# A change to a kernel

A Trainium2 kernel in raw Bass. Each change is traced through the code before it is run; then its result is given, and at the end why.

## The inputs

The reference program's inputs, by name, type and shape:

~~~text
L0_attn_video: float32 [8, 512, 128]
L0_attn_Wq: float32 [128, 128]
L0_attn_bq: float32 [128]
L0_attn_Wk: float32 [128, 128]
L0_attn_bk: float32 [128]
L0_attn_Wv: float32 [128, 128]
L0_attn_bv: float32 [128]
L0_attn_Wo: float32 [128, 128]
L0_attn_bo: float32 [128]
L0_attn_proj: float32 [32, 8]
L0_attn_W1: float32 [512, 128]
L0_attn_b1: float32 [512]
L0_attn_W2: float32 [128, 512]
L0_attn_b2: float32 [128]
L0_attn_g2: float32 [128]
L0_attn_be2: float32 [128]
L0_attn_g3: float32 [128]
L0_attn_be3: float32 [128]
L0_ffn_gate_W: float32 [8, 128]
L0_ffn_gate_b: float32 [8]
L0_ffn_wi_W: float32 [512, 128]
L0_ffn_wi_b: float32 [512]
L0_ffn_wo_W: float32 [128, 512]
L0_ffn_wo_b: float32 [128]
L0_ffn_lora_A: float32 [8, 4, 128]
L0_ffn_lora_B: float32 [8, 512, 4]
L0_c: float32 [8, 128]
L0_wmod: float32 [128, 768]
L1_attn_wq: float32 [128, 1024]
L1_attn_wk: float32 [128, 1024]
L1_attn_wv: float32 [128, 1024]
L1_attn_wo: float32 [1024, 128]
L1_attn_W1: float32 [16, 64, 64]
L1_attn_b1: float32 [16, 1, 64]
L1_attn_theta: float32 [16, 64, 1]
L1_attn_theta_bias: float32 [16, 1, 1]
L1_attn_alpha: float32 [64]
L1_attn_gamma: float32 [16, 1, 64]
L1_attn_beta: float32 [16, 1, 64]
L1_ffn_W_r: float32 [128, 128]
L1_ffn_W_k: float32 [128, 128]
L1_ffn_W_v: float32 [128, 128]
L1_ffn_mu_r: float32 [128]
L1_ffn_mu_k: float32 [128]
L1_c: float32 [8, 128]
L1_wmod: float32 [128, 768]
~~~

## The kernel

This version passes the check below. Parts that the changes do not touch are left out, as marked.

~~~python
from contextlib import ExitStack
import numpy as np
import concourse.bass as bass
from concourse import mybir
F32 = mybir.dt.float32
BF16 = mybir.dt.bfloat16
ALU = mybir.AluOpType
ACT = mybir.ActivationFunctionType
AX = mybir.AxisListType.X
B, N, D = 8, 512, 128
PAIRS = B // 2
T = N // 128
H0, DH, M = 16, 8, 32
FEAT = H0 * M
G = FEAT // 128
FF = 512
NF = FF // 128
E, R = 8, 4
GA = E + E * R
H, HD, K = 16, 64, 64
NJ = N // K
HW = H * HD
HP = H // 2
HH = H // 2
HALF = HH * HD
C = HD + 1
EPS_K, LN_EPS, TTT_EPS = 1e-4, 1e-5, 1e-6
NORM = DH ** -0.25
ROOT_HD = 8.0
def views(spec):
    where, at = {}, 0
    for name, width in spec:
        where[name] = (at, width)
        at += width
    return where, at
PACKS = {
# ... lines 37 to 39 left out
    "compose": [("wqT", HP * D), ("wo", HP * D)],
    "attn": [("ident", 128), ("wq", D), ("wk", D), ("wv", D), ("half_square", H0), ("proj", FEAT)],
    "attn2": [("ctx_mask", 128), ("wo0", D), ("w1", FF), ("w2", NF * D)],
    "expert": [("gate_a", GA), ("wi", FF), ("wof", NF * D), ("lora_b", FF), ("first", E)],
# ... lines 44 to 47 left out
def shape_constants():
    head_of_dim = np.arange(D) // DH
    head_of_feat = np.arange(FEAT) // M
    same = (head_of_dim[:, None] == head_of_feat[None, :]).astype(np.float32)
    return {
        "ident": np.eye(128, dtype=np.float32),
        "proj_mask": same * np.float32(NORM),
        "ctx_mask": (np.arange(128)[:, None] % M // DH == np.arange(128)[None, :] // M).astype(np.float32),
        "half_square": (head_of_dim[:, None] == np.arange(H0)[None, :]).astype(np.float32) * np.float32(0.5 * NORM * NORM),
        "first": np.tile(np.arange(E, 0, -1, dtype=np.float32)[None, :], (128, 1)),
        "token_rate": np.tile(1.0 / np.arange(1, K + 1, dtype=np.float32), 2)[:, None].astype(np.float32),
    }
(LN1_STATS, LN1, QKV, Q_SHIFT, K_MAX, STABLE, K_SHIFT, K_FEATURES, CONTEXT, Q_FEATURES, ATTEND, ATTN_T, PROJECT, LN2, FF1, FF2,
 LN3, LN4, GATE, LORA, EXPERT1, EXPERT2, LN5, N_STEPS) = range(24)
(MIX_STATS, MIX_NORM, MIX_SHIFT, MIX_IN, MIX_OUT, N_MIX) = range(6)
SLOTS = 2 * NJ
FIRST_ORDER = "1010111010010110100101100101010111010100001010"
ROUND_ORDER = "rk1k0ls10navqsnzbcql0avzk0kbdlc1aedvz1wleb1wavqkyzcy0lfbcqdfkalevzdwnybeav0zokck01flbdq0qcwaeyvz1dqfblwo11kncayvze10dbqk1lfec1wy0wlyadvz1bf0ea0vkzoqwq1cly0bdckffeaqvzobdlkw10cavzlewbyyd0cavmz0bfdekqkl0fcqeawwvyzy1dofk0lfmq10eaw0vzb0qlcyd1mbo1ewcqya1vz0bcfdn1defwyewy1offm0o1m"
LAST_ORDER = "rkmslmavzbkclsavzkqbdqclkaevlzwydbaevwzkcbkcldqyfaevzmwqdlfbkayvzceoqbfldcwklavymzbecfdkqavzwelbdocqkwayvzlmdqfybaevwzfykceblodfkcwavqydzlbfeawvykqzcqbckledofawyvzqebldfwqceayvkzmbdwqcolfeyawkvdmzybfelwofcayvzqbcdfqemwoydewmyffmommmmm"
PER_TOKEN = {"v": SLOTS, "z": SLOTS, "w": SLOTS, "y": SLOTS, "0": N_STEPS, "1": N_STEPS, "r": 1, "s": 2, "k": SLOTS, "l": SLOTS, "a": SLOTS, "b": SLOTS, "c": SLOTS, "d": SLOTS,
             "q": SLOTS, "e": SLOTS, "f": SLOTS, "o": NJ, "m": 2 * N_MIX}
WARM = {
    "h2T1_0": 14, "umT1_0": 6, "h3T0_0": 4, "h3T1_0": 20, "fq11_0": 12, "o6_3": 8, "o7_3": 8,
}
def turns():
    taken = dict.fromkeys(PER_TOKEN, 0)
    for what in FIRST_ORDER + ROUND_ORDER.replace("n", "") + (PAIRS - 2) * ROUND_ORDER.replace("n", "m") + LAST_ORDER:
        pair, step = divmod(taken[what], PER_TOKEN[what])
        taken[what] += 1
        if pair < PAIRS:
            yield what, pair, step
    assert all(taken[what] >= PAIRS * n for what, n in PER_TOKEN.items()), taken
PER_BATCH = [f"ln{n}_{what}" for n in range(1, 6) for what in ("var", "std", "hat")]
PER_BATCH += ["k_max_ready", "k_stab_ready", "k_shifted", "k_exp", "q_exp", "x_layer0"]
PER_PAIR = [
    "x_moved", "dve_step", "rate_sig", "w_started",
    "w_ready", "z_squared", "z_var", "z_std", "scale_ready", "g_hat", "grad_base", "grad_ready", "k_scaled", "dw_done",
    "zq_squared", "zq_inv", "zq_ready", "att_step", "zq_var", "zq_std", "ln6_var", "ln6_std", "ln6_hat", "mix_ready", "key_ready", "x_ttt", "x_final",
]
def build(nc, a, out):
    with ExitStack() as ctx:
        def sb(name, shape, dtype=F32):
            return ctx.enter_context(nc.sbuf_tensor(name, shape, dtype))
        def new_sem(name):
            return ctx.enter_context(nc.semaphore(name))
        ps = ctx.enter_context(nc.psum_tensor("ps", [128, 8, 512], F32))
        bank = [ps[:, i, :] for i in range(8)]
        tile = {n: sb(f"pack_{n}", [128, views(PACKS[n])[1]]) for n in ("cols", "attn", "attn2", "expert", "ttt", "rows")}
        def part(pack, name):
            at, width = views(PACKS[pack])[0][name]
            return tile[pack][:, at:at + width]
        cT = tile["cols"][:, 0:2 * B].rearrange("p (l b) -> p l b", l=2)
        b_q0, b_k0, g2, be2, mu_r, mu_k, alpha, token_rate, b_1, b_i, betaT, gammaT = (
            part("cols", n) for n in ("bq", "bk", "g2", "be2", "mu_r", "mu_k", "alpha", "token_rate", "b1", "bi", "beta", "gamma"))
        ident, w_q0, w_k0, w_v0, half_square, proj_bd = (part("attn", n) for n in ("ident", "wq", "wk", "wv", "half_square", "proj"))
        w_o0, w_1 = (part("attn2", n) for n in ("wo0", "w1"))
        ctx_mask = part("attn2", "ctx_mask")
        w_2 = part("attn2", "w2").rearrange("p (f d) -> p f d", f=NF)
        w_ga, w_i, lora_b, first = (part("expert", n) for n in ("gate_a", "wi", "lora_b", "first"))
        w_of = part("expert", "wof").rearrange("p (f d) -> p f d", f=NF)
        w_k1, w_q1, w_r, w_kf, w_vf = (part("ttt", n) for n in ("wk1", "wq1", "w_r", "w_kf", "w_vf"))
# ... lines 109 to 127 left out
        L = []
        for u in range(2):
            tiles = sb(f"tiles{u}", [128, 6, N])
            rows_ = sb(f"feats{u}", [128, 4, 512])
            L.append(dict(
# ... lines 133 to 135 left out
                qT=tiles[:, 2, :], q2=tiles[:, 3, :], kT=tiles[:, 4, :], k2=tiles[:, 5, :],
                v=sb(f"v{u}", [128, T, D]), qmax=sb(f"qmax{u}", [128, T, H0]), qd=sb(f"qd{u}", [128, T, H0]), qf=tiles[:, 2:6, :],
                big=rows_, ek=sb(f"ek{u}", [128, T, G, 129]), kmax=sb(f"kmax{u}", [128, T, H0]),
                kmx=sb(f"kmx{u}", [128, H0]), stab=sb(f"stab{u}", [H0, 1]), sd=sb(f"sd{u}", [H0, H0]),
                ctx=sb(f"ctx{u}", [128, G, 36]), y=sb(f"y{u}", [128, T, D]),
                lg=sb(f"lg{u}", [128, T, E]), lm=sb(f"lm{u}", [128, T]), eq=sb(f"eq{u}", [128, T, E]),
                um=sb(f"um{u}", [128, T, E * R]), umT=sb(f"umT{u}", [128, N]),
            ))
            L[u]["rden"] = L[u]["qmax"]
        xc_pair = sb("xc", [128, 2, NJ, D])
        h3_pair = sb("h3", [128, 2, NJ, 2, K])
# ... lines 147 to 188 left out
        s_mean = mix_k[0:C, 0:H]
        names = [f"{n}_{u}" for n in PER_BATCH for u in range(2)] + PER_PAIR
        names += [f"filled_{i}" for i in range(8)] + [f"drained_{i}" for i in range(8)]
        S = {n: new_sem(n) for n in names}
# ... lines 193 to 206 left out
        def loaded(eng, name):
            eng.wait_ge(loaded_sem[name], 16 * len(loads[name]))
        LEVELS = HD.bit_length() - 1
        N_LAYER0_SET = 6
        N_POOL_SET = N_LAYER0_SET + 4 + 10 + 1 + LEVELS + LEVELS + 1 + 1 + 5 + 1 + 2
# ... lines 212 to 215 left out
        def chunk(p, j):
            return h3_pair[:, p % 2, j, :, :].rearrange("p b t -> p (b t)")
        def slot_of(p, s):
            return (p, s, s // 2, s % 2, SLOTS * p + s, slice(HH * (s % 2), HH * (s % 2 + 1)), slice(HALF * (s % 2), HALF * (s % 2 + 1)))
        @block.tensor
        def _(pe):
# ... lines 222 to 224 left out
            def begin(name):
                first = 8 - ring[1]
                b = first + ring[0] % ring[1]
                ring[0] += 1
                if count[b]:
                    pe.wait_ge(S[f"drained_{b}"], count[b])
                count[b] += 1
                for _ in range(WARM.get(name, 0)):
                    mm(bank[b], ident_bf[:, :], ident_bf[:, :].unsqueeze(1).broadcast_to([128, 4, 128]), start=True, stop=True)
                fills[name] = (b, count[b])
                return b
            def end(ins, b):
                ins.then_inc(S[f"filled_{b}"], 1)
            def ready(name):
                b, n = fills[name]
                pe.wait_ge(S[f"drained_{b}"], n)
# ... lines 241 to 248 left out
            for g in range(HP):
                last = mm(bank[1][:, 0:D], betaT[:, g:g + 1].broadcast_to([128, 128]), s_wo[:, g, :], start=(g == 0), stop=(g == HP - 1))
            last.then_inc(pe_set, 1)
            loaded(pe, "attn")
# ... lines 253 to 255 left out
            def transposed_hat(name, p, u, sem):
                b = begin(f"{name}{u}_{p}")
                pe.wait_ge(S[f"{sem}_{u}"], p + 1)
                for t in range(T):
                    last = nc.tensor.transpose(bank[b][:, t * 128:(t + 1) * 128], L[u]["hat"][:, t, :], ident[:, :])
                end(last, b)
            def layer0(p, step, u):
                l = L[u]
                if step == LN1:
                    transposed_hat("hT", p, u, "ln1_hat")
                elif step == QKV:
                    ready(f"hT{u}_{p}")
                    for n, (w, name) in enumerate(((w_q0, "qT"), (w_k0, "kT"))):
                        b = begin(f"{name}{u}_{p}")
                        end(mm(bank[b], w[:, :], l["hT"][:, :], start=True, stop=True), b)
                    b = begin(f"v{u}_{p}")
                    for t in range(T):
                        last = mm(bank[b][:, t * D:(t + 1) * D], l["hT"][:, t * 128:(t + 1) * 128], w_v0[:, :], start=True, stop=True)
                    end(last, b)
                    b = begin(f"gates{u}_{p}")
                    for k in range(2):
                        last = mm(bank[b][:, k * D:(k + 1) * D], mod_all[:, 2 + 3 * k, 2 * p + u:2 * p + u + 1].broadcast_to([128, 128]),
                                  ident, start=True, stop=True)
                    end(last, b)
                elif step in (Q_SHIFT, K_MAX):
                    name, src = ("xq", "qT") if step == Q_SHIFT else ("xk", "kT")
                    ready(f"{src}{u}_{p}")
                    if step == Q_SHIFT:
                        b = begin(f"dq{u}_{p}")
                        for t in range(T):
                            last = mm(bank[b][:, t * H0:(t + 1) * H0], l["q2"][:, t * 128:(t + 1) * 128], half_square[:, :], start=True, stop=True)
                        end(last, b)
                    for t in range(T):
                        b = begin(f"{name}{u}{t}_{p}")
                        end(mm(bank[b], l[src][:, t * 128:(t + 1) * 128], proj_bd[:, :], start=True, stop=True), b)
                elif step == STABLE:
                    b = begin(f"kmT{u}_{p}")
                    pe.wait_ge(S[f"k_max_ready_{u}"], p + 1)
                    end(nc.tensor.transpose(bank[b][0:H0, 0:128], l["kmx"][:, :], ident[:, :]), b)
                elif step == Q_FEATURES:
                    pe.wait_ge(S[f"q_exp_{u}"], T * (p + 1))
                    for g in range(G):
                        b = begin(f"fq{u}{g}_{p}")
                        for t in range(T):
                            last = nc.tensor.transpose(bank[b][:, t * 128:(t + 1) * 128], l["big"][:, t, g * 128:(g + 1) * 128], ident[:, :])
                        end(last, b)
                    b = begin(f"ctxT{u}_{p}")
                    ready(f"ctx{u}_{p}")
                    for n in range(2):
                        last = nc.tensor.transpose(bank[b][:, n * 128:(n + 1) * 128], l["y"][:, n, :], ident[:, :])
                    end(last, b)
                elif step == K_SHIFT:
                    b = begin(f"kb{u}_{p}")
                    pe.wait_ge(S[f"k_stab_ready_{u}"], p + 1)
                    for t in range(T):
                        o = bank[b][:, t * H0:(t + 1) * H0]
                        mm(o, l["k2"][:, t * 128:(t + 1) * 128], half_square[:, :], start=True, stop=False)
                        last = mm(o, ones[0:H0, :], l["sd"][:, :], start=False, stop=True)
                    end(last, b)
                elif step == CONTEXT:
                    loaded(pe, "attn2")
                    pe.wait_ge(S[f"k_exp_{u}"], T * (p + 1))
                    ready(f"v{u}_{p}")
                    b = begin(f"ctx{u}_{p}")
                    for at, sums in ((0, False), (256, True)):
                        for t in range(T):
                            for g in range(G):
                                rows_g = slice(32 * g, 32 * g + 32)
                                last = mm(bank[b][rows_g, at:at + 129], ones[:, 0:32] if sums else l["v"][:, t, rows_g], l["ek"][:, t, g, :],
                                          start=(t == 0), stop=(t == T - 1))
                    end(last, b)
# ... lines 327 to 359 left out
                elif step == FF2:
# ... lines 361 to 363 left out
                    for t in range(T):
                        o = bank[b][:, t * D:(t + 1) * D]
                        mm(o, l["kT"][:, t * 128:(t + 1) * 128], ident[:, :], start=True, stop=False, is_transpose=True)
                        for f in range(NF):
                            last = mm(o, l["big"][:, f, t * 128:(t + 1) * 128], w_2[:, f, :], start=False, stop=(f == NF - 1))
                    end(last, b)
                elif step == LN4:
# ... lines 371 to 390 left out
                elif step == EXPERT2:
# ... lines 392 to 394 left out
                    for t in range(T):
                        for f in range(NF):
                            last = mm(bank[b][:, t * D:(t + 1) * D], l["big"][:, f, t * 128:(t + 1) * 128], w_of[:, f, :],
                                      start=(f == 0), stop=(f == NF - 1))
                    end(last, b)
                elif step == LN5:
                    transposed_hat("h3T", p, u, "ln5_hat")
            def turned(name, src, wait):
                b = begin(name)
                wait()
                for g in range(4):
                    last = nc.tensor.transpose(bank[b][:, g * 128:(g + 1) * 128], src[:, g * 128:(g + 1) * 128], ident[:, :])
                end(last, b)
            def predict(b, src, f):
                for h in range(HH * f, HH * (f + 1)):
                    for c in range(2):
                        last = mm(bank[b][64 * c:64 * c + 64, (h % HH) * HD:(h % HH + 1) * HD],
                                  src[:, h, 64 * c:64 * c + 64], w_sb[:, f, c, h % HH, :], start=True, stop=True)
                end(last, b)
            def gate_row(b, p, k, n):
                for c in range(2):
                    last = mm(bank[b][64 * c:64 * c + 64, 0:D], mod_all[:, k, 2 * p + c:2 * p + c + 1].broadcast_to([128, 64]), ident,
                              start=True, stop=True)
                end(last, b)
            def start_state(p, f):
                for n in (2 * f, 2 * f + 1):
                    if p:
                        pe.wait_ge(S["w_ready"], (SLOTS + 2) * p - 1 + f)
                    elif count[n]:
                        pe.wait_ge(S[f"drained_{n}"], count[n])
                    for part in range(3):
                        last = mm(bank[n][0:C, :], ident_bf[0:C, 0:C],
                                  w_parts[:, part, HH * f:HH * (f + 1), :].rearrange("c h d -> c (h d)"),
                                  start=(part == 0), stop=(part == 2), skip_group_check=True)
                last.then_inc(S["w_started"], 1)
            def start(p):
                for u in range(2):
                    ready(f"h3T{u}_{p}")
                b = begin(f"rate_{p}")
                for j in range(NJ):
                    last = mm(bank[b][:, j * H:(j + 1) * H], chunk(p, j), w_theta[:, :], start=True, stop=True)
                end(last, b)
                gate_row(begin(f"g_att_{p}"), p, 8, 0)
# ... lines 438 to 473 left out
            def attended(p, j):
                b = begin(f"o{j}_{p}")
                for f in range(2):
                    ready(f"zT_{SLOTS * p + 2 * j + f}")
                mm(bank[b][:, 0:D], chunk(p, j), w_qo[:, :], start=True, stop=False)
                for g in range(HP):
                    last = mm(bank[b][:, 0:D], zT[:, g, :], g_wo[:, g, :], start=False, stop=(g == HP - 1))
                end(last, b)
# ... lines 482 to 523 left out
        def filled(eng, name):
            b, n = fills[name]
            eng.wait_ge(S[f"filled_{b}"], n)
            return bank[b]
        def drained(name):
            return S[f"drained_{fills[name][0]}"]
        def ready(eng, name):
            b, n = fills[name]
            eng.wait_ge(S[f"drained_{b}"], n)
        @block.scalar
        def _(act):
            loaded(act, "mod")
            nc.scalar.activation(s_sig[:, :, :], cT, ACT.Sigmoid).then_inc(act_set, 1)
            act.wait_ge(pe_set, 2)
            nc.scalar.copy(w_qo[:, :], bank[0][:, 0:D])
            nc.scalar.copy(bc_out1[:, :], bank[1][:, 0:D]).then_inc(act_set, 1)
            loaded(act, "attn")
            act.wait_ge(dve_set, 3)
            act.wait_ge(pool_set, N_LAYER0_SET)
            def root(name, src, dst, u=None, scale=1.0, eps=LN_EPS):
                key = name if u is None else f"{name}_{u}"
                nc.scalar.activation(dst, src, ACT.Sqrt, bias=eps, scale=scale).then_inc(S[key], 1)
            def modulated(name, dst, shift, scl_):
                src = filled(act, name)
                nc.scalar.activation(dst, src, ACT.Identity, bias=shift, scale=scl_)\
                   .then_inc(drained(name), 1)
            def layer0(p, step, u):
                l, c = L[u], 2 * p + u
                roots = {LN1_STATS: "ln1", PROJECT: "ln2", FF2: "ln3", LN3: "ln4", EXPERT2: "ln5"}
                if step == LN1:
                    modulated(f"hT{u}_{p}", l["hT"][:, :], mod_all[:, 0, c:c + 1], mod_all[:, 1, c:c + 1])
                elif step == QKV:
                    for name, dst, dst2, bias in (("qT", "qT", "q2", b_q0), ("kT", "kT", "k2", b_k0)):
                        src = filled(act, f"{name}{u}_{p}")
                        nc.scalar.activation(l[dst][:, :], src, ACT.Identity, bias=bias[:, :])
                        nc.scalar.activation(l[dst2][:, :], src, ACT.Square, bias=bias[:, :]).then_inc(drained(f"{name}{u}_{p}"), 1)
                    src = filled(act, f"gates{u}_{p}")
                    nc.scalar.copy(g_ab0[:, u, :, :].rearrange("p k d -> p (k d)"), src[:, 0:2 * D]).then_inc(drained(f"gates{u}_{p}"), 1)
                elif step == K_MAX:
                    for t in range(T):
                        src = filled(act, f"xk{u}{t}_{p}")
                        nc.scalar.copy(l["ek"][:, t, :, 0:128], src.rearrange("p (g f) -> p g f", g=G)).then_inc(drained(f"xk{u}{t}_{p}"), 1)
                elif step == STABLE:
                    for t in range(T):
                        ready(act, f"xq{u}{t}_{p}")
                        nc.scalar.activation(l["big"][:, t, :], l["big"][:, t, :], ACT.Exp).then_inc(S[f"q_exp_{u}"], 1)
                elif step == Q_FEATURES:
                    ready(act, f"kb{u}_{p}")
                    for g in range(G):
                        src = filled(act, f"fq{u}{g}_{p}")
                        nc.scalar.activation(l["qf"][:, g, :], src, ACT.Identity, bias=EPS_K).then_inc(drained(f"fq{u}{g}_{p}"), 1)
                    src = filled(act, f"ctxT{u}_{p}")
                    nc.scalar.copy(l["ctx"][:, :, 0:32], src[:, 0:128].rearrange("p (g d) -> p g d", g=G))
                    nc.scalar.copy(l["ctx"][:, :, 32:36], src[:, 128:256].rearrange("p (g h e) -> p g h e", g=G, e=DH)[:, :, :, 0]).then_inc(drained(f"ctxT{u}_{p}"), 1)
                elif step == K_FEATURES:
                    for t in range(T):
                        act.wait_ge(S[f"k_shifted_{u}"], T * p + t + 1)
                        nc.scalar.activation(l["ek"][:, t, :, 0:128], l["ek"][:, t, :, 0:128], ACT.Exp).then_inc(S[f"k_exp_{u}"], 1)
                elif step == ATTN_T:
                    src = filled(act, f"attnT{u}_{p}")
                    nc.scalar.copy(l["q2"][:, :], src).then_inc(drained(f"attnT{u}_{p}"), 1)
                elif step == LN2:
                    modulated(f"x1T{u}_{p}", l["kT"][:, :], be2[:, :], g2[:, :])
                elif step in (FF1, EXPERT1):
                    name, bias = ("f1", b_1) if step == FF1 else ("f2", b_i)
                    for f in range(NF):
                        src = filled(act, f"{name}{u}{f}_{p}")
                        nc.scalar.activation(l["big"][:, f, :], src, ACT.Relu, bias=bias[:, f:f + 1]).then_inc(drained(f"{name}{u}{f}_{p}"), 1)
                elif step == LN4:
                    modulated(f"h2T{u}_{p}", l["hT"][:, :], mod_all[:, 3, c:c + 1], mod_all[:, 4, c:c + 1])
                elif step == LORA:
                    src = filled(act, f"umT{u}_{p}")
                    nc.scalar.copy(l["umT"][0:E * R, :], src[0:E * R, :]).then_inc(drained(f"umT{u}_{p}"), 1)
                elif step == LN5:
                    if p == 0:
# ... lines 599 to 608 left out
            def state(f):
                nc.scalar.copy(w_sb[:, f, :, :, :].rearrange("p b h d -> p (b h d)"),
                               ps[0:C, 2 * f:2 * f + 2, :].rearrange("p a c -> p (a c)")).then_inc(S["w_ready"], 1)
            def split_heads(key, dst, f):
                src = filled(act, key).rearrange("p (g t) -> p g t", g=4)
                d = dst[0:HD, HH * f:HH * (f + 1), :].rearrange("p (g e) t -> p g e t", e=2)
                nc.scalar.copy(d[:, :, 0, :], src[0:HD])
                nc.scalar.copy(d[:, :, 1, :], src[HD:128]).then_inc(drained(key), 1)
            def start(p):
                ready(act, f"rate_{p}")
                nc.scalar.activation(eta[:, :, :], eta[:, :, :], ACT.Sigmoid).then_inc(S["rate_sig"], 1)
                src = filled(act, f"g_att_{p}")
                if p >= 2:
                    act.wait_ge(S["x_ttt"], NJ * (p - 1))
                nc.scalar.copy(g_att[:, p % 2, :], src[:, 0:D]).then_inc(drained(f"g_att_{p}"), 1)
            def slot(what, p, s):
                p, s, j, f, g, hs, cols = slot_of(p, s)
                if what == "k":
                    src = filled(act, f"k1_{g}")
                    if g >= 2:
                        act.wait_ge(S["k_scaled"], g - 1)
                    nc.scalar.copy(k_tok[:, cols], src).then_inc(drained(f"k1_{g}"), 1)
                elif what == "l":
                    split_heads(f"kT_{g}", kT1, f)
# ... lines 633 to 645 left out
                elif what == "e":
# ... lines 647 to 649 left out
                    nc.scalar.activation(sqq, src, ACT.Square).then_inc(S["zq_squared"], 1)
                    nc.scalar.copy(zq_hat[:, cols], src).then_inc(drained(f"zq_{g}"), 1)
                elif what == "w":
                    act.wait_ge(S["zq_var"], g + 1)
                    nc.scalar.activation(qstd[:, hs], qsum[:, hs], ACT.Sqrt, bias=TTT_EPS, scale=1.0 / HD).then_inc(S["zq_std"], 1)
                elif what == "f":
                    src = filled(act, f"zT_{g}")
                    nc.scalar.copy(zT[:, 4 * f:4 * f + 4, :].rearrange("p g t -> p (g t)"), src).then_inc(drained(f"zT_{g}"), 1)
            def attended(p, j):
                src = filled(act, f"o{j}_{p}")
                if NJ * p + j >= 2:
                    act.wait_ge(S["x_ttt"], NJ * p + j - 1)
                nc.scalar.copy(att1[:, j % 2, :], src[:, 0:D]).then_inc(drained(f"o{j}_{p}"), 1)
            def mixing(p, step):
                half, step = divmod(step, N_MIX)
                n = 2 * p + half
                if step == MIX_STATS:
                    act.wait_ge(S["ln6_var"], n + 1)
                    nc.scalar.activation(std6[:, :], mv6[:, :, 1], ACT.Sqrt, bias=LN_EPS).then_inc(S["ln6_std"], 1)
                    if half == 0:
                        src = filled(act, f"g_mix_{p}")
                        nc.scalar.copy(g_mix[:, :], src[:, 0:D]).then_inc(drained(f"g_mix_{p}"), 1)
                elif step == MIX_NORM:
                    src = filled(act, f"h4_{n}").rearrange("p (j b t) -> p j b t", j=4, b=2)
# ... lines 674 to 699 left out
        def _(dve):
            V = nc.vector
            steps = [0]
            def counted(ins, sem):
                steps[0] += 1
                ins.then_inc(sem, 1)
                return steps[0]
            def link0(ins):
                dve.wait_ge(set_step, counted(ins, set_step))
# ... lines 709 to 711 left out
            link0(V.tensor_tensor(rate[:, :], token_rate, alpha, ALU.add))
            link0(V.tensor_scalar(rate[:, :], rate[:, :], 0.0, -ROOT_HD / HD, ALU.max, ALU.mult))
            V.tensor_scalar(mu_r, mu_r, -1.0, None, ALU.add)
            V.tensor_scalar(mu_k, mu_k, -1.0, None, ALU.add)
# ... lines 716 to 721 left out
            link0(V.tensor_scalar(size, gv, -1.0, None, ALU.mult))
            link0(V.tensor_tensor(size, size, gv, ALU.max))
            link0(V.tensor_scalar(size, size, 0.25, None, ALU.max))
            link0(V.scalar_tensor_tensor(gv, sign, -1.0, size, ALU.add, ALU.mult))
            loaded(dve, "attn")
            V.tensor_tensor(proj_bd, proj_bd, s_mask, ALU.mult).then_inc(dve_set, 2)
            dve.wait_ge(dve_set, 3)
            dve.wait_ge(pool_set, N_LAYER0_SET)
            def go_on(ins):
                return counted(ins, S["dve_step"])
            def settled(n):
                dve.wait_ge(S["dve_step"], n)
            def link(ins):
                settled(go_on(ins))
            def over(ap, n):
                return ap.unsqueeze(1).broadcast_to([128, n, D])
            def norm_stats(name, u, src):
                l = L[u]
                for t in range(T):
                    n = go_on(V.bn_stats(l["stats"][:, t, :], src[:, t, :]))
                settled(n)
                for t in range(T):
                    last = V.bn_aggr(l["mv"][:, t, :], l["stats"][:, t, :])
                last.then_inc(S[f"{name}_var_{u}"], 1)
            def norm_apply(name, p, u, src):
                l = L[u]
                dve.wait_ge(S[f"{name}_std_{u}"], p + 1)
                link(V.reciprocal(l["inv"][:, :], l["std"][:, :]))
                for t in range(T):
                    last = V.tensor_scalar(l["hat"][:, t, :], src[:, t, :], l["mv"][:, t, 0:1], l["inv"][:, t:t + 1],
                                           ALU.subtract, ALU.mult)
                last.then_inc(S[f"{name}_hat_{u}"], 1)
            def add_row(name, p, u, row):
                src = filled(dve, f"{name}{u}_{p}").rearrange("p (t d) -> p t d", t=T)
                V.tensor_tensor(L[u]["y"][:, :, :], src, over(row[:, :], T), ALU.add).then_inc(drained(f"{name}{u}_{p}"), 1)
                ready(dve, f"{name}{u}_{p}")
            biased = [0, 0]
            def layer0(p, step, u):
                l = L[u]
                if step == LN1_STATS:
                    dve.wait_ge(x_loaded[u], 16 * (p + 1))
                    norm_stats("ln1", u, x[:, u, :, :])
                elif step == LN1:
                    if p:
                        filled(dve, f"h3T{u}_{p - 1}")
                    norm_apply("ln1", p, u, x[:, u, :, :])
                elif step == QKV:
                    src = filled(dve, f"v{u}_{p}").rearrange("p (t d) -> p t d", t=T)
                    V.tensor_tensor(l["v"][:, :, :], src, over(bc_v0[:, :], T), ALU.add).then_inc(drained(f"v{u}_{p}"), 1)
                    ready(dve, f"gates{u}_{p}")
                    V.tensor_tensor(gg3[:, u, 0, :], g_ab0[:, u, 0, :], bc_g3[:, :], ALU.mult)
                    link(V.tensor_tensor(gg3[:, u, 1, :], g_ab0[:, u, 0, :], bc_be3[:, :], ALU.mult))
                    go_on(V.tensor_tensor(g_ab0[:, u, 0, :], g_ab0[:, u, 1, :], bc_wo[:, :], ALU.mult))
                elif step == Q_SHIFT:
                    src = filled(dve, f"dq{u}_{p}")
                    V.tensor_copy(l["qd"][:, :, :].rearrange("p t h -> p (t h)"), src[:, 0:T * H0]).then_inc(drained(f"dq{u}_{p}"), 1)
                    for t in range(T):
                        src = filled(dve, f"xq{u}{t}_{p}").rearrange("p (h m) -> p h m", h=H0)
                        link(V.tensor_reduce(l["qmax"][:, t, :], src, AX, ALU.max))
                        if t == 0:
                            ready(dve, f"dq{u}_{p}")
                        link(V.tensor_tensor(l["qmax"][:, t, :], l["qmax"][:, t, :], l["qd"][:, t, :], ALU.add))
                        V.tensor_tensor(l["big"][:, t, :].rearrange("p (h m) -> p h m", h=H0), src,
                                        l["qmax"][:, t, :].unsqueeze(2).broadcast_to([128, H0, M]), ALU.subtract)\
                         .then_inc(drained(f"xq{u}{t}_{p}"), 1)
                elif step == K_MAX:
                    for t in range(T):
                        ready(dve, f"xk{u}{t}_{p}")
                        n = go_on(V.tensor_reduce(l["kmax"][:, t, :].rearrange("p (g h) -> p g h", g=G), l["ek"][:, t, :, 0:128].rearrange("p g (h m) -> p g h m", m=M), AX, ALU.max))
                    settled(n)
                    V.tensor_reduce(l["kmx"][:, :], l["kmax"][:, :, :].rearrange("p t h -> p h t"), AX, ALU.max).then_inc(S[f"k_max_ready_{u}"], 1)
                elif step == STABLE:
                    src = filled(dve, f"kmT{u}_{p}")
                    V.tensor_reduce(l["stab"][:, :], src[0:H0, 0:128], AX, ALU.max).then_inc(drained(f"kmT{u}_{p}"), 1)
                    ready(dve, f"kmT{u}_{p}")
                    V.tensor_scalar(l["sd"][:, :], ident[0:H0, 0:H0], l["stab"][:, :], None, ALU.mult).then_inc(S[f"k_stab_ready_{u}"], 1)
                elif step == K_SHIFT:
                    src = filled(dve, f"kb{u}_{p}")
                    V.tensor_copy(l["kmax"][:, :, :].rearrange("p t h -> p (t h)"), src[:, 0:T * H0]).then_inc(drained(f"kb{u}_{p}"), 1)
                    ready(dve, f"kb{u}_{p}")
                    for t in range(T):
                        e = l["ek"][:, t, :, 0:128].rearrange("p g (h m) -> p g h m", m=M)
                        off = l["kmax"][:, t, :].rearrange("p (g h) -> p g h", g=G).unsqueeze(3).broadcast_to([128, G, H0 // G, M])
                        V.tensor_tensor(e, e, off, ALU.subtract)\
                         .then_inc(S[f"k_shifted_{u}"], 1)
                elif step == CONTEXT:
                    loaded(dve, "attn2")
                    src = filled(dve, f"ctx{u}_{p}")
                    V.scalar_tensor_tensor(l["y"][:, 0, :], src[:, 0:128], src[:, 128:129], ctx_mask, ALU.add, ALU.mult)
                    V.scalar_tensor_tensor(l["y"][:, 1, :], src[:, 256:384], src[:, 384:385], ctx_mask, ALU.add, ALU.mult).then_inc(drained(f"ctx{u}_{p}"), 1)
                elif step == ATTEND:
                    for half in range(2):
                        src = filled(dve, f"num{u}{half}_{p}").rearrange("p (t c) -> p t c", t=2)[:, :, 0:36 * G].rearrange("p t (g e) -> p t g e", g=G)
                        den = l["rden"][:, 2 * half:2 * half + 2, :].rearrange("p t (g h) -> p t g h", g=G)
                        link(V.reciprocal(den, src[:, :, :, 32:36]))
                        for t in (2 * half, 2 * half + 1):
                            last = V.tensor_tensor(l["y"][:, t, :].rearrange("p (g h d) -> p g h d", g=G, d=DH),
                                                   src[:, t % 2, :, 0:32].rearrange("p g (h d) -> p g h d", d=DH),
                                                   den[:, t % 2].unsqueeze(3).broadcast_to([128, G, H0 // G, DH]), ALU.mult)
                        last.then_inc(drained(f"num{u}{half}_{p}"), 1)
                    biased[u] = go_on(V.tensor_tensor(x[:, u, :, :], x[:, u, :, :], over(gg3[:, u, 1, :], T), ALU.add))
                elif step == PROJECT:
                    add_row("y1", p, u, bc_o0)
# ... lines 825 to 830 left out
                elif step == LN3:
                    dve.wait_ge(S[f"ln3_var_{u}"], p + 1)
                    for t in range(T):
                        V.scalar_tensor_tensor(l["y"][:, t, :], l["y"][:, t, :], l["mv"][:, t, 0:1], gg3[:, u, 0, :], ALU.subtract, ALU.mult)
                    dve.wait_ge(S[f"ln3_std_{u}"], p + 1)
                    link(V.reciprocal(l["inv"][:, :], l["std"][:, :]))
                    settled(biased[u])
                    for t in range(T):
                        n = go_on(V.scalar_tensor_tensor(x[:, u, t, :], l["y"][:, t, :], l["inv"][:, t:t + 1], x[:, u, t, :], ALU.mult, ALU.add))
                    settled(n)
                    norm_stats("ln4", u, x[:, u, :, :])
                elif step == LN4:
                    norm_apply("ln4", p, u, x[:, u, :, :])
                elif step == GATE:
                    loaded(dve, "expert")
                    src = filled(dve, f"gate{u}_{p}")[:, 0:T * GA].rearrange("p (t c) -> p t c", t=T)
                    lg, eq, lm = l["lg"][:, :, :], l["eq"][:, :, :], l["lm"]
                    link(V.tensor_tensor(lg, src[:, :, 0:E], bc_gate[:, :].unsqueeze(1).broadcast_to([128, T, E]), ALU.add))
                    link(V.tensor_reduce(lm[:, :], lg, AX, ALU.max))
                    link(V.tensor_tensor(eq, lg, lm[:, :].unsqueeze(2).broadcast_to([128, T, E]), ALU.is_ge))
                    link(V.tensor_tensor(eq, eq, first[:, :].unsqueeze(1).broadcast_to([128, T, E]), ALU.mult))
                    link(V.tensor_reduce(lm[:, :], eq, AX, ALU.max))
                    link(V.tensor_tensor(eq, eq, lm[:, :].unsqueeze(2).broadcast_to([128, T, E]), ALU.is_equal))
                    V.tensor_tensor(l["um"][:, :, :].rearrange("p t (e r) -> p t e r", e=E),
                                    src[:, :, E:E + E * R].rearrange("p t (e r) -> p t e r", e=E),
                                    eq.unsqueeze(3).broadcast_to([128, T, E, R]), ALU.mult).then_inc(drained(f"gate{u}_{p}"), 1)
                elif step == EXPERT1:
                    dve.wait_ge(S[f"ln4_hat_{u}"], p + 1)
                    biased[u] = go_on(V.tensor_tensor(x[:, u, :, :], x[:, u, :, :], over(g_ab0[:, u, 0, :], T), ALU.add))
                elif step == EXPERT2:
                    src = filled(dve, f"y3{u}_{p}").rearrange("p (t d) -> p t d", t=T)
# ... lines 862 to 869 left out
            def heads(ap):
                return ap.rearrange("p (h d) -> p h d", h=HH)
            def per_head(ap):
                return ap.unsqueeze(2).broadcast_to([ap.shape[0], HH, HD])
            half_way = [0, 0]
            def slot(what, p, s):
                p, s, j, f, g, hs, cols = slot_of(p, s)
                if what == "a":
                    dve.wait_ge(S["z_squared"], g + 1)
                    V.tensor_reduce(ssum[:, hs], heads(sq[:, :]), AX, ALU.add).then_inc(S["z_var"], 1)
                elif what == "z":
                    dve.wait_ge(S["z_std"], g + 1)
                    link(V.reciprocal(zinv[:, hs], zstd[:, hs]))
                    V.tensor_tensor(heads(zhat[:, cols]), heads(filled(dve, f"z_{g}")), per_head(zinv[:, hs]), ALU.mult).then_inc(drained(f"z_{g}"), 1)
                    V.tensor_tensor(scl[:, hs], zinv[:, hs], eta[:, j, hs], ALU.mult).then_inc(S["scale_ready"], 1)
                elif what == "b":
# ... lines 886 to 888 left out
                    ready(dve, f"z_{g}")
                    half_way[0] = go_on(V.tensor_tensor(tmp[:, :], gbase[:, cols], zhat[:, cols], ALU.mult))
                    half_way[1] = go_on(V.tensor_reduce(c12[:, f, 0, :], heads(gbase[:, cols]), AX, ALU.add))
                elif what == "c":
                    settled(half_way[0])
                    link(V.tensor_reduce(c12[:, f, 1, :], heads(tmp[:, :]), AX, ALU.add))
                    link(V.tensor_tensor(heads(tmp[:, :]), heads(zhat[:, cols]), per_head(c12[:, f, 1, :]), ALU.mult))
                    V.tensor_tensor(gbase[:, cols], gbase[:, cols], tmp[:, :], ALU.subtract).then_inc(S["grad_base"], 1)
                    settled(half_way[1])
                    dve.wait_ge(S["grad_base"], g + 1)
# ... lines 899 to 901 left out
                elif what == "e":
                    dve.wait_ge(S["zq_squared"], g + 1)
                    V.tensor_reduce(qsum[:, hs], heads(sqq), AX, ALU.add).then_inc(S["zq_var"], 1)
                elif what == "y":
                    dve.wait_ge(S["zq_std"], g + 1)
                    V.reciprocal(qinv[:, hs], qstd[:, hs]).then_inc(S["zq_inv"], 1)
            def start(p):
                if p == 0:
                    dve.wait_ge(pool_set, N_POOL_SET)
                src = filled(dve, f"rate_{p}")[:, 0:NJ * H].rearrange("p (j h) -> p j h", j=NJ)
                V.tensor_tensor(eta[:, :, :], src, bc_tb[:, :].unsqueeze(1).broadcast_to([128, NJ, H]), ALU.add).then_inc(drained(f"rate_{p}"), 1)
                dve.wait_ge(S["rate_sig"], p + 1)
                link(V.tensor_scalar(eta[:, :, :], eta[:, :, :], rate[:, :], None, ALU.mult))
            def mixing(p, step):
                half, step = divmod(step, N_MIX)
                n = 2 * p + half
                xh = xc_pair[:, p % 2, 4 * half:4 * half + 4, :]
                if step == MIX_STATS:
                    dve.wait_ge(S["x_ttt"], NJ * p + 4 * half + 4)
                    for j in range(4):
                        k = go_on(V.bn_stats(stats6[:, j, :], xh[:, j, :]))
                    settled(k)
                    for j in range(4):
                        last = V.bn_aggr(mv6[:, j, :], stats6[:, j, :])
                    last.then_inc(S["ln6_var"], 1)
                elif step == MIX_NORM:
                    dve.wait_ge(S["ln6_std"], n + 1)
                    link(V.reciprocal(inv6[:, :], std6[:, :]))
                    for j in range(4):
                        last = V.tensor_scalar(hat6[:, j, :], xh[:, j, :], mv6[:, j, 0:1], inv6[:, j:j + 1], ALU.subtract, ALU.mult)
                    last.then_inc(S["ln6_hat"], 1)
                elif step == MIX_SHIFT:
                    ready(dve, f"h4_{n}")
                    V.tensor_tensor(diff[:, :, :, 1:K], h4[:, :, :, 1:K], h4[:, :, :, 0:K - 1], ALU.subtract)
                    V.tensor_tensor(diff[:, 1:4, :, 0], h4[:, 1:4, :, 0], h4[:, 0:3, :, K - 1], ALU.subtract)
                    if half == 0:
                        V.tensor_copy(diff[:, 0, :, 0], h4[:, 0, :, 0])
                        link(V.tensor_copy(h4_last[:, :], h4[:, 3, :, K - 1]))
                    else:
                        link(V.tensor_tensor(diff[:, 0, :, 0], h4[:, 0, :, 0], h4_last[:, :], ALU.subtract))
                    V.scalar_tensor_tensor(mix_k[:, :], diff_flat, mu_k[:, :], h4_flat, ALU.mult, ALU.add).then_inc(S["mix_ready"], 1)
                    V.scalar_tensor_tensor(mix_r[:, :], diff_flat, mu_r[:, :], h4_flat, ALU.mult, ALU.add).then_inc(S["mix_ready"], 1)
                elif step == MIX_OUT:
# ... lines 945 to 949 left out
                    o3 = diff_flat.rearrange("p (j d) -> p j d", j=4)
                    link(V.tensor_tensor(o3, o3, over(g_mix[:, :], 4), ALU.mult))
                    V.tensor_tensor(xh, xh, o3, ALU.add).then_inc(S["x_final"], 1)
            steps[0] = 0
# ... lines 954 to 964 left out
            def load(name):
                for dst, src in loads[name]:
                    sp.dma_start(dst, src).then_inc(loaded_sem[name], 16)
            def load_x(p):
                for u in range(2):
                    if p:
                        sp.wait_ge(S[f"ln5_hat_{u}"], p)
                    sp.dma_start(x[:, u, :, :], x_dram[2 * p + u, :, :, :]).then_inc(x_loaded[u], 16)
            def move_x(p):
                if p >= 2:
                    sp.wait_ge(out_stored, 64 * (p - 1))
                for b in range(2):
                    sp.wait_ge(S[f"x_layer0_{b}"], p + 1)
                    for odd in range(2):
                        sp.dma_start(xc_pair[64 * b:64 * b + 64, p % 2, :, :].rearrange("p (t o) d -> p t o d", o=2)[:, :, odd, :],
                                     x[64 * odd:64 * odd + 64, b, :, :]).then_inc(S["x_moved"], 16)
                sp.wait_ge(S["x_moved"], 64 * (p + 1))
            def store(p, half):
                sp.wait_ge(S["x_final"], 2 * p + half + 1)
                for b in range(2):
                    sp.dma_start(out_dram[2 * p + b, :, 4 * half:4 * half + 4, :],
                                 xc_pair[64 * b:64 * b + 64, p % 2, 4 * half:4 * half + 4, :]).then_inc(out_stored, 16)
# ... lines 987 to 1002 left out
        def _(pool):
            P = nc.gpsimd
            done = [0]
            def then(ins):
                done[0] += 1
                ins.then_inc(pool_set, 1)
                pool.wait_ge(pool_set, done[0])
# ... lines 1010 to 1057 left out
            def heads(ap):
                return ap.rearrange("p (h d) -> p h d", h=HH)
            def per_head(ap):
                return ap.unsqueeze(2).broadcast_to([128, HH, HD])
            def slot(what, p, s):
                p, s, j, f, g, hs, cols = slot_of(p, s)
                if what == "z":
# ... lines 1065 to 1070 left out
                    P.tensor_tensor(k_sc[:, hs, 0:HD], heads(k_tok[:, cols]), per_head(scl[:, hs]), ALU.mult)
                    P.tensor_copy(k_sc[:, hs, HD:C], scl[:, hs].unsqueeze(2)).then_inc(S["k_scaled"], 1)
                elif what == "y":
                    ready(pool, f"zq_{g}")
                    pool.wait_ge(S["zq_inv"], g + 1)
                    P.tensor_tensor(heads(zq_hat[:, cols]), heads(zq_hat[:, cols]), per_head(qinv[:, hs]), ALU.mult).then_inc(S["zq_ready"], 1)
            def attended(p, j):
                ready(pool, f"o{j}_{p}")
                n, at = NJ * p + j, att1[:, j % 2, :]
                P.tensor_tensor(at, at, bc_out1[:, :], ALU.add).then_inc(S["att_step"], 1)
                pool.wait_ge(S["att_step"], 2 * n + 1)
                ready(pool, f"g_att_{p}")
                P.tensor_tensor(at, at, g_att[:, p % 2, :], ALU.mult).then_inc(S["att_step"], 1)
                pool.wait_ge(S["att_step"], 2 * n + 2)
                if j == 0:
                    pool.wait_ge(S["x_moved"], 64 * (p + 1))
                to = xc_pair[:, p % 2, j, :]
                P.tensor_tensor(to, to, at, ALU.add).then_inc(S["x_ttt"], 1)
# ... lines 1089 to 1093 left out
def laid_out(i):
    v = {n: np.asarray(x) for n, x in i.items()}
    col = lambda n: v[n].reshape(-1, 128).T
    row = lambda n: v[n].reshape(1, -1)
# ... lines 1098 to 1102 left out
    parts = {
        "cols": dict(c0=v["L0_c"].T, c1=v["L1_c"].T, bq=col("L0_attn_bq"), bk=col("L0_attn_bk"), g2=col("L0_attn_g2"), be2=col("L0_attn_be2"),
                     mu_r=col("L1_ffn_mu_r"), mu_k=col("L1_ffn_mu_k"), alpha=np.tile(v["L1_attn_alpha"], 2)[:, None],
# ... lines 1106 to 1108 left out
        "attn": dict(ident=const["ident"], wq=v["L0_attn_Wq"].T, wk=v["L0_attn_Wk"].T, wv=v["L0_attn_Wv"].T, half_square=const["half_square"],
                     proj=np.tile(v["L0_attn_proj"].T, (H0, H0))),
# ... lines 1111 to 1122 left out
def kernel(**inputs):
    import concourse.bacc as bacc
    from concourse.bass_utils import run_bass_kernel_spmd
    arrays = laid_out(inputs)
    nc = bacc.Bacc("TRN2", target_bir_lowering=False, num_devices=1, dynamic_dma_scratch_size=1024)
    aps = {n: nc.dram_tensor(f"in_{n}", v.shape, mybir.dt.from_np(v.dtype), kind="ExternalInput").ap() for n, v in arrays.items()}
    out = nc.dram_tensor("out_x", (B, N, D), F32, kind="ExternalOutput").ap()
    build(nc, aps, out)
    r = run_bass_kernel_spmd(nc, [{f"in_{n}": v for n, v in arrays.items()}], core_ids=[0])
    return r.results[0]["out_x"]
~~~

## The check

Each version is built for the chip and then run in the instruction-level simulator with its race detector on. The run must end, and the outputs must be finite and agree with the reference within bounds. A version can fail by a data race, a semaphore race, a deadlock, NaN or inf, wrong values, a read of memory that it has not written, or a refusal by the build. The simulator fills memory that was never written with NaN and refuses most reads of bytes that still belong to an earlier tile.

## Change 1, to the kernel above

~~~diff
--- before.py
+++ after.py
@@ -78,7 +78,7 @@
             yield what, pair, step
     assert all(taken[what] >= PAIRS * n for what, n in PER_TOKEN.items()), taken
 PER_BATCH = [f"ln{n}_{what}" for n in range(1, 6) for what in ("var", "std", "hat")]
-PER_BATCH += ["k_max_ready", "k_stab_ready", "k_shifted", "k_exp", "q_exp", "x_layer0"]
+PER_BATCH += ["k_max_ready", "k_stab_ready", "k_shifted", "q_shifted", "k_exp", "q_exp", "x_layer0"]
 PER_PAIR = [
     "x_moved", "dve_step", "rate_sig", "w_started",
     "w_ready", "z_squared", "z_var", "z_std", "scale_ready", "g_hat", "grad_base", "grad_ready", "k_scaled", "dw_done",
@@ -285,9 +285,15 @@
                         for t in range(T):
                             last = mm(bank[b][:, t * H0:(t + 1) * H0], l["q2"][:, t * 128:(t + 1) * 128], half_square[:, :], start=True, stop=True)
                         end(last, b)
-                    for t in range(T):
-                        b = begin(f"{name}{u}{t}_{p}")
-                        end(mm(bank[b], l[src][:, t * 128:(t + 1) * 128], proj_bd[:, :], start=True, stop=True), b)
+                    into = [begin(f"{name}{u}{t}_{p}") for t in range(T)]
+                    for turn in range(T):
+                        for g in range(G):
+                            t = (turn + g) % T
+                            rows_g = slice(32 * g, 32 * g + 32)
+                            last = mm(bank[into[t]][:, g * 128:(g + 1) * 128], l[src][rows_g, t * 128:(t + 1) * 128],
+                                      proj_bd[rows_g, g * 128:(g + 1) * 128], start=True, stop=True)
+                            if turn == T - 1:
+                                end(last, into[t])
                 elif step == STABLE:
                     b = begin(f"kmT{u}_{p}")
                     pe.wait_ge(S[f"k_max_ready_{u}"], p + 1)
@@ -559,13 +565,16 @@
                         nc.scalar.activation(l[dst2][:, :], src, ACT.Square, bias=bias[:, :]).then_inc(drained(f"{name}{u}_{p}"), 1)
                     src = filled(act, f"gates{u}_{p}")
                     nc.scalar.copy(g_ab0[:, u, :, :].rearrange("p k d -> p (k d)"), src[:, 0:2 * D]).then_inc(drained(f"gates{u}_{p}"), 1)
+                elif step == Q_SHIFT:
+                    for t in range(T):
+                        nc.scalar.copy(l["big"][:, t, :], filled(act, f"xq{u}{t}_{p}")).then_inc(drained(f"xq{u}{t}_{p}"), 1)
                 elif step == K_MAX:
                     for t in range(T):
                         src = filled(act, f"xk{u}{t}_{p}")
                         nc.scalar.copy(l["ek"][:, t, :, 0:128], src.rearrange("p (g f) -> p g f", g=G)).then_inc(drained(f"xk{u}{t}_{p}"), 1)
                 elif step == STABLE:
                     for t in range(T):
-                        ready(act, f"xq{u}{t}_{p}")
+                        act.wait_ge(S[f"q_shifted_{u}"], T * p + t + 1)
                         nc.scalar.activation(l["big"][:, t, :], l["big"][:, t, :], ACT.Exp).then_inc(S[f"q_exp_{u}"], 1)
                 elif step == Q_FEATURES:
                     ready(act, f"kb{u}_{p}")
@@ -776,14 +785,14 @@
                     src = filled(dve, f"dq{u}_{p}")
                     V.tensor_copy(l["qd"][:, :, :].rearrange("p t h -> p (t h)"), src[:, 0:T * H0]).then_inc(drained(f"dq{u}_{p}"), 1)
                     for t in range(T):
-                        src = filled(dve, f"xq{u}{t}_{p}").rearrange("p (h m) -> p h m", h=H0)
+                        ready(dve, f"xq{u}{t}_{p}")
+                        src = l["big"][:, t, :].rearrange("p (h m) -> p h m", h=H0)
                         link(V.tensor_reduce(l["qmax"][:, t, :], src, AX, ALU.max))
                         if t == 0:
                             ready(dve, f"dq{u}_{p}")
                         link(V.tensor_tensor(l["qmax"][:, t, :], l["qmax"][:, t, :], l["qd"][:, t, :], ALU.add))
-                        V.tensor_tensor(l["big"][:, t, :].rearrange("p (h m) -> p h m", h=H0), src,
-                                        l["qmax"][:, t, :].unsqueeze(2).broadcast_to([128, H0, M]), ALU.subtract)\
-                         .then_inc(drained(f"xq{u}{t}_{p}"), 1)
+                        V.tensor_tensor(src, src, l["qmax"][:, t, :].unsqueeze(2).broadcast_to([128, H0, M]), ALU.subtract)\
+                         .then_inc(S[f"q_shifted_{u}"], 1)
                 elif step == K_MAX:
                     for t in range(T):
                         ready(dve, f"xk{u}{t}_{p}")
~~~

### Trace

1. The hunks, in order.
 - `PER_BATCH` gains `"q_shifted"`, so semaphores `q_shifted_0` and `q_shifted_1` are made.
 - PE, steps Q_SHIFT and K_MAX: four matmuls with K=128, N=512 become sixteen with K=32, N=128. They go into four ring banks held together in `into`. Operands are `l[src][rows_g, ...]` and `proj_bd[rows_g, ...]`.
 - ACT gains a Q_SHIFT branch that copies banks `xq{u}{t}` into `l["big"][:, t, :]` and increments `drained`.
 - ACT, STABLE: the wait moves from drained to `q_shifted_{u}` at `T*p + t + 1`.
 - DVE, Q_SHIFT: source is now `big` in SBUF after `ready(dve, xq...)`. The subtraction is in place and increments `q_shifted_{u}`.

2. Semaphores. The printed `names` list grows by two: 22 PER_BATCH names times 2 is 44, plus 27 PER_PAIR and 16 bank semaphores gives 87. The Trainium skill's overview gives 256 per core, and some of them are reserved; the unprinted ones would need to exceed 160. No SBUF is added.

3. Are the numbers still right? `proj_mask` is nonzero only where `d // 8 == feat // 32`. Features 128g to 128g+127 belong to heads 4g to 4g+3, whose dims are 32g to 32g+31. For g=0 that is rows 0-31, for g=3 rows 96-127, which is `rows_g`. The dropped products are all zero, because DVE multiplies `proj_bd` by `s_mask` during setup. Values are kept.

4. Loop by hand, T=G=4, `t = (turn + g) % T`.
 - turn 0: g0 to into[0], g1 to into[1], g2 to into[2], g3 to into[3].
 - turn 1: g0 to into[1], g1 to into[2], g2 to into[3], g3 to into[0].
 - turn 2: g0 to into[2], g1 to into[3], g2 to into[0], g3 to into[1].
 - turn 3: g0 to into[3], g1 to into[0], g2 to into[1], g3 to into[2].
 Each bank receives every g once, and its last write is in turn 3, where `end(last, into[t])` runs. All 512 columns are covered and each bank gets exactly one `filled` increment, as its `count` expects.

5. Flags. Each matmul has `start=True`. It clears written bits for the whole bank but not data, and nothing accumulates later, so a second column block does not spoil the first.

6. Does taking four banks before any fill hang? `start_state` uses banks 0 to 3, so the ring may shrink to the four banks 4 to 7. Example: dq in 4, xq0 in 5, xq1 in 6, xq2 in 7, xq3 back in 4. `begin` for xq3 needs dq drained. DVE's first work in Q_SHIFT is `tensor_copy(l["qd"]...)` with `then_inc(drained(dq))`, and dq was ended before these begins, so no xq fill is needed. For xk, the old loop also had to obtain all four banks within this turn, and DVE's K_MAX waits for all four. A bank freed only in a later DVE turn would therefore have blocked the old code too. No cycle arises from the printed lines.

7. ACT's new turn. ACT waits for xq fills, whose PE inputs come from `ready(qT)` in an earlier step. DVE then waits for ACT's drain, and ACT's STABLE waits for DVE's `q_shifted`, a later step. There is one direction only.

8. Count of `q_shifted_{u}`: DVE adds four per pair. For p=0, t=0 the wait is 1; t=3 waits 4; p=3, t=3 waits 16, against 4*4=16 increments. One engine increments it in order, so no other increment can meet the wait.

9. `big` hazards. Before ACT's copy, PE may have read `big` in EXPERT2 of the previous pair. The copy waits for `filled` on a later PE matmul, and the Trainium skill's TensorE page has matmuls finishing in program order, so those reads are over. ACT writes, `ready(dve, ...)` orders DVE's reduce, `link` completes `qmax`, the subtraction overwrites in place with identical patterns, and `q_shifted` orders Exp. `q_exp` still orders PE's transposes. This chain is complete.

10. Legality. ACT reads fp32 PSUM and writes SBUF, which is allowed. Both matmul operands start at partitions 0, 32, 64 or 96, with K=32 and M=128, and the output starts at partition 0. These are tile positions (0,0), (32,0), (64,0), (96,0), which are legal row tiles. The body of `mm` is left out (inside lines 222 to 248).

11. Which matmuls may run together? Previously each matmul in this loop used all 128 rows and hence the whole array. Now g selects the row tile. The Trainium skill's TensorE page says matmuls in distinct row groups run concurrently, with starts about 4 ns apart. The PSUM page adds that two TensorE writes from different row tiles of one tiling mode into one bank and quadrant raise a collision, with error 1004 seen at four or more fp32 columns. Software must synchronise them.

12. Does the rotation keep banks apart? Within one turn it does: banks 0, 1, 2, 3. Across the boundary, turn 0 g1 writes into[1] from row tile 32 as matmul number 2. Turn 1 g0 writes into[1] from row tile 0 as matmul number 5. Number 5 needs only row tile 0, which number 1 leaves; number 2 started after number 1 and has the same 128 columns, so it can still be streaming. Both write all four quadrants of into[1].

13. Does any line order those two? The begins all precede the loop, `end` increments only in turn 3, and there is no PE wait between the sixteen matmuls. Only queue order remains. In-order completion does not stop simultaneous writes to the bank. The same pairing recurs: number 3 with number 6 on into[2], number 4 with number 7 on into[3], and again at the turn 1/2 and 2/3 boundaries. Different columns do not help, since the collision is per bank and quadrant.

14. Contrast with CONTEXT and `predict`. Those slice the output at `rows_g` or `64 * c`, which gives column tiles on disjoint partitions. The PSUM page allows these in one bank at once. They do not cover row tiles. K_SHIFT's K=16 matmul shares row tile 0 with the K=128 matmul before it, so those two overlap in rows.

15. Weighing. Values, counts, buffer hand-offs and the bank ring all close. The open finding is the unordered pair of row tiles in one bank, met first in Q_SHIFT of pair 0 and repeated in every Q_SHIFT and K_MAX. The rotation narrows the overlap but leaves no ordering across a turn boundary. Whether the detector goes by ordering or by simulated overlap is the remaining doubt. The forecast is a PSUM bank conflict between TensorE writes; if the detector ignores that pair, the version would pass.

Verdict before the run: it fails with a data race (chance of passing: 40 in 100).

### Result

The version failed with a data race.

~~~text
PsumBankConflict: PSUM bank conflict (core 0): PE WRITE(ps) and the earlier PE WRITE(ps) both use PSUM bank 0, partitions 0-31, and nothing orders them: the earlier instruction is PE instruction #50 and engine PE is only synchronized with PE instructions through #37. PSUM collision: two Tensor Engine matmuls from different row tiles (stationary operands at SBUF partitions 32 and 0, tiling mode 32x128) write the same PSUM bank quadrant (partitions 0-127 and 0-127) without ordering. The PE array runs different row tiles of one tiling mode concurrently; on trn2 this is NRT error 1004 (PSUM_COLLISION) at 4 or more fp32 columns per matmul and silently wrong sums at 1-2 columns.
Prior Instruction I-115 :  PE Matmult out=[dt.float32@ps_set+128:[[4096, 128], [1, 128]]] in=[dt.float32@pack_attn_set+33936:[[1040, 32], [1, 128]], dt.float32@tiles1_set+99456:[[3072, 32], [1, 128]]] start_tensor_calc=True stop_tensor_calc=True tile_size=(32, 128) tile_position=(32, 0) 
Current Instruction I-118 :  PE Matmult out=[dt.float32@ps_set:[[4096, 128], [1, 128]]] in=[dt.float32@pack_attn_set+528:[[1040, 32], [1, 128]], dt.float32@tiles1_set+1152:[[3072, 32], [1, 128]]] start_tensor_calc=True stop_tensor_calc=True tile_size=(32, 128) tile_position=(0, 0) 
~~~

## Trying a fix

Steps 12 and 13 found it: prior I-115 (#50, row tile 32, columns from 128) is matmul number 2, current I-118 (row tile 0) number 5. Both write `into[1]`, here bank 0; PE is synchronized only through #37. Each turn's end needs a completion wait.

~~~diff
--- before.py
+++ after.py
@@ -81,5 +81,5 @@
 PER_BATCH += ["k_max_ready", "k_stab_ready", "k_shifted", "q_shifted", "k_exp", "q_exp", "x_layer0"]
 PER_PAIR = [
-    "x_moved", "dve_step", "rate_sig", "w_started",
+    "x_moved", "dve_step", "row_turn", "rate_sig", "w_started",
     "w_ready", "z_squared", "z_var", "z_std", "scale_ready", "g_hat", "grad_base", "grad_ready", "k_scaled", "dw_done",
     "zq_squared", "zq_inv", "zq_ready", "att_step", "zq_var", "zq_std", "ln6_var", "ln6_std", "ln6_hat", "mix_ready", "key_ready", "x_ttt", "x_final",
@@ -254,4 +254,5 @@
             pe.wait_ge(dve_set, 3)
             pe.wait_ge(pool_set, N_LAYER0_SET)
+            row_turns = [0]
             def transposed_hat(name, p, u, sem):
                 b = begin(f"{name}{u}_{p}")
@@ -295,4 +296,8 @@
                             if turn == T - 1:
                                 end(last, into[t])
+                        if turn < T - 1:
+                            row_turns[0] += 1
+                            last.then_inc(S["row_turn"], 1)
+                            pe.wait_ge(S["row_turn"], row_turns[0])
                 elif step == STABLE:
                     b = begin(f"kmT{u}_{p}")
~~~

Matmuls complete in order, so the increment on each turn's fourth covers all four, and the wait separates turns; four row tiles still share a turn on four banks. Only PE increments `row_turn`, always after the previous wait, reaching 3 * 2 * 8 = 48. It costs one semaphore. `end` still handles turn 3, and `drained` orders bank reuse. The main risk is a hidden fault in ACT's new `Q_SHIFT` turn, or a left-out dispatch; passing looks likely. Chance of passing: 82 in 100.

The patched version passed the check.

The run confirms that a completion wait between turns closes the conflict in `Q_SHIFT` and `K_MAX`, and that ScalarE's new turn ends with right values; it was not run on a chip. The patch cures the fault and keeps sixteen row-tiled matmuls. It gives up all overlap across a turn boundary, where each later matmul shares a bank with just one matmul of the turn before.

## Why change 1 failed

The deciding rule stands in the message and in the Trainium skill's PSUM and TensorE pages: row tiles of one tiling mode run concurrently, and two of them may not write the same bank and quadrant unordered, even in different columns. In the kernel before the change, one K=128 matmul filled each bank alone. A chip can be harmed too: the PSUM page measured error 1004 at four or more columns, and here there are 128.

The trace in hindsight. Steps 11 to 13 decided it.

- Step 2, "would need to exceed 160": 256 − 87 = 169, and of the 256 on the core some are reserved, so the bound is below 169.
- Step 12, "banks 0, 1, 2, 3": these are indices of `into`; the message shows `into[1]` in bank 0.

Step 13's list for the first boundary omits number 1 with number 8 on `into[0]`.

The doubt of step 15 is settled: the detector objects to missing ordering, since its text reports that "nothing orders them". Step 10 left the body of `mm` open; the message confirms the row tiles for the pair it names. The failing run did not test steps 6 and 7. The patched version ran to its end with the same four begins before the loop and the same ScalarE turn, so no deadlock arose there.

To carry over. When a full-height matmul is split over several row tiles of one tiling mode, list for each PSUM bank and quadrant which row tiles write it, and find a wait or an explicit drain between any two that differ; queue order and disjoint columns do not suffice.
